# A change to a kernel

A Trainium2 kernel in raw Bass. Each change is traced through the code before it is run; then its result is given, and at the end why.

## The inputs

From the reference program:

~~~python
kernel_name = 'mk_adj_ffn_d1_adj_r2_af7ca8'
~~~

The reference program's inputs, by name, type and shape:

~~~text
x: float32 [16, 512, 128]
adj: int32 [16, 512, 512]
L0_gnn_W: float32 [128, 128]
L0_gnn_a: float32 [1, 256]
L0_ffn_Wr: float32 [128, 8]
L0_ffn_br: float32 [8]
L0_ffn_W1: float32 [8, 128, 256]
L0_ffn_b1: float32 [8, 256]
L0_ffn_W2: float32 [8, 256, 128]
L0_ffn_b2: float32 [8, 128]
L0_ffn_gamma: float32 [128]
L0_ffn_beta: float32 [128]
~~~

## The kernel

This version passes the check below.

~~~python
from contextlib import ExitStack
import concourse.bass as bass
from concourse import mybir
F32 = mybir.dt.float32
BF16 = mybir.dt.bfloat16
I32 = mybir.dt.int32
U32 = mybir.dt.uint32
ALU = mybir.AluOpType
ACT = mybir.ActivationFunctionType
AX_X = mybir.AxisListType.X
P = 128
MASKED = float(2**53)
ALPHA = 0.2
LN_EPS = 1e-5
CAPACITY_FACTOR = 1.25
TOP_K = 2
def batch_at(half, n):
    h = half + n // 2
    return 2 * h + n % 2, h, n % 2
def gat_moe_kernel(nc, x, adj, gnn_w, gnn_a, w_router, b_router, w1, b1, w2, b2, gamma, beta, out):
    B, N, D = x.shape
    E, _, F = w1.shape
    T = N // P
    FC = F // P
    KC = TOP_K * FC
    WHX = D + 2
    BANK = 512
    assert D == P and N == BANK and T * T == 16 and B % 2 == 0 and B >= 8 and KC == 4
    capacity = float(-(-int(B * N * CAPACITY_FACTOR) // E))
    x_dram = x.rearrange("b (p t) d -> b p t d", t=T)
    out_dram = out.rearrange("b (p t) d -> b p t d", t=T)
    adj_dram = adj.rearrange("b (p t) j -> b p t j", t=T)
    with ExitStack() as ctx:
        def sb(name, shape, dt=F32):
            return ctx.enter_context(nc.sbuf_tensor(name, shape, dt))
        def psum(name, shape, dt=F32):
            return ctx.enter_context(nc.psum_tensor(name, shape, dt))
        def sem(name):
            return ctx.enter_context(nc.semaphore(name))
        x_all = sb("x_all", [P, B, T * D])
        x1b_all = sb("x1b_all", [P, B, T * D])
        x2t_all = sb("x2t_all", [P, B, N])
        x2_sum = sb("x2_sum", [P, B])
        ident = sb("ident", [P, P])
        ones = sb("ones", [P, P])
        minus_half = sb("minus_half", [P, T])
        gnn_w_sb = sb("gnn_w_sb", [P, D])
        a_src = sb("a_src", [P, 1])
        a_dst = sb("a_dst", [P, 1])
        a_dst_wide = sb("a_dst_wide", [P, P])
        wh_weights = sb("wh_weights", [P, D + 1])
        dst_weights = sb("dst_weights", [P, P])
        beta_less_one = sb("beta_less_one", [P, D])
        gamma_bc = sb("gamma_bc", [P, D])
        adj_sb = [sb(f"adj_sb{i}", [P, T, N], I32) for i in range(2)]
        mask = sb("mask", [P, T, N], BF16)
        xn = sb("xn", [P, T, D])
        xnt = sb("xnt", [P, N])
        whx = [sb(f"whx{i}", [P, T, WHX]) for i in range(2)]
        masked_dst = sb("masked_dst", [P, T, N])
        leaky = sb("leaky", [P, T, N])
        logit = sb("logit", [P, T, N])
        prob_t = sb("prob_t", [P, T, N])
        dst_max = sb("dst_max", [P, T])
        z_max = sb("z_max", [P, T])
        row_max = sb("row_max", [P, T])
        shift_pos = sb("shift_pos", [P, T])
        shift_neg = sb("shift_neg", [P, T])
        inv_sum = sb("inv_sum", [P, T])
        h_att = sb("h_att", [P, T, D])
        h_exp = sb("h_exp", [P, T * D])
        x1_part = sb("x1_part", [P, T * D])
        x1s = [sb(f"x1s{i}", [P, T * D]) for i in range(2)]
        x2s = [sb(f"x2s{i}", [P, T * D]) for i in range(2)]
        bn1 = sb("bn1", [P, T, 6])
        mv1 = [sb(f"mv1_{i}", [P, T, 2]) for i in range(2)]
        veps1 = sb("veps1", [P, T])
        rstd1 = [sb(f"rstd1_{i}", [P, T]) for i in range(2)]
        mr1 = sb("mr1", [P, T])
        nb1 = [sb(f"nb1_{i}", [P, T]) for i in range(2)]
        bn2 = sb("bn2", [P, T, 6])
        mv2 = [sb(f"mv2_{i}", [P, T, 2]) for i in range(2)]
        nm2 = sb("nm2", [P, T])
        veps2 = sb("veps2", [P, T])
        rstd2 = sb("rstd2", [P, T])
        bn3 = sb("bn3", [P, T, 6])
        mv3 = [sb(f"mv3_{i}", [P, T, 2]) for i in range(2)]
        veps3 = sb("veps3", [P, T])
        rstd3 = [sb(f"rstd3_{i}", [P, T]) for i in range(2)]
        wr_sb = sb("wr_sb", [P, E])
        br_sb = sb("br_sb", [B, E])
        b1_sb = sb("b1_sb", [E, F])
        b2_sb = sb("b2_sb", [E, D])
        expert_iota = sb("expert_iota", [B, E])
        r_logit = sb("r_logit", [B, E])
        r_scaled = sb("r_scaled", [B, E])
        r_exp = sb("r_exp", [B, E])
        r_weight = sb("r_weight", [B, E])
        r_scale = sb("r_scale", [B, E])
        r_s1 = sb("r_s1", [B, 4])
        r_s2 = sb("r_s2", [B, 4])
        top_val = sb("top_val", [B, 8])
        top_idx = sb("top_idx", [B, 8], U32)
        top_idxf = sb("top_idxf", [B, 8])
        top_w = sb("top_w", [B, 4])
        onehot = sb("onehot", [B, TOP_K, E])
        w_dense = sb("w_dense", [B, E])
        w_diag = sb("w_diag", [B, B, TOP_K])
        idx_diag = sb("idx_diag", [B, B, TOP_K])
        onehot_t = sb("onehot_t", [E, B, TOP_K])
        w_dense_t = sb("w_dense_t", [E, B])
        expert_row = sb("expert_row", [1, B * TOP_K], I32)
        gate_bc = sb("gate_bc", [P, B * TOP_K])
        b1_sel = sb("b1_sel", [P, FC, B * TOP_K])
        b2_mix = adj_sb[0][:].rearrange("p t n -> p (t n)").bitcast(F32).rearrange("p (b d) -> p b d", d=D)
        w1s = [sb(f"w1s{i}", [P, TOP_K, F]) for i in range(2)]
        w2r = [sb(f"w2r{i}", [P, TOP_K, FC, D]) for i in range(2)]
        w2s = [sb(f"w2s{i}", [P, TOP_K, FC, D]) for i in range(2)]
        hidden = [masked_dst, leaky]
        spare = [buf[:].rearrange("p t (u n) -> p (t u) n", u=N // P)[:, q * T:(q + 1) * T, :].rearrange("p t d -> p (t d)")
                 for buf in (logit, prob_t) for q in range(T)]
        x2b, zs, out_sb, zg = spare[0:2], spare[2:4], spare[4:6], spare[6]
        banks = psum("banks", [P, 8, BANK])
        tr_ps = banks[:, 0, :]
        dst_ps = banks[:, 1, :]
        wh_ps = banks[:, 2:4, :].rearrange("p b (u n) -> p (b u) n", u=2)
        lt_ps = [banks[:, 4, :], banks[:, 5, :]]
        av_ps = banks[:, 6:8, :].rearrange("p b (u n) -> p (b u) n", u=2)
        r_ps = banks[:, 0, :]
        r2_ps = banks[:, 1, :]
        b2_ps = banks[:, 4:8, :].rearrange("p b (u d) -> p (b u) d", d=D)
        hid_ps = [banks[:, i, :] for i in range(4)]
        y_ps = [banks[:, 4, :], banks[:, 5, :]]
        s_x = [sem("x_loaded0"), sem("x_loaded1")]
        s_adj = [sem("adj_loaded0"), sem("adj_loaded1")]
        s_gw = sem("gnn_weights_loaded")
        s_rw = sem("router_weights_loaded")
        s_gb = sem("gamma_beta_loaded")
        s_const = sem("pool_constants")
        s_ident = sem("identity_zeroed")
        s_dconst = sem("vector_constants")
        s_prep_ps = sem("gnn_weights_in_psum")
        s_prep = sem("gnn_weights_ready")
        s_bn1 = sem("bn1_stats")
        s_mv1 = sem("mean_var1")
        s_pch1 = sem("norm1_chain")
        s_pch2 = sem("norm2_chain")
        s_pch3 = sem("norm3_chain")
        s_rstd1 = sem("rstd1_ready")
        s_xn = sem("xn_ready")
        s_xt_ps = sem("xn_transposed")
        s_xt = sem("xnt_ready")
        s_wh_ps = sem("wh_in_psum")
        s_wh = sem("whx_ready")
        s_dst = sem("dst_in_psum")
        s_mask = sem("mask_ready")
        s_md = sem("masked_dst_ready")
        s_dch = sem("vector_chain")
        s_shift = sem("shifts_ready")
        s_leaky = sem("leaky_ready")
        s_logit = sem("logit_ready")
        s_lt = sem("logits_transposed")
        s_prob = sem("probs_ready")
        s_av = sem("attended")
        s_inv = sem("inverse_sums_ready")
        s_hatt = sem("h_att_ready")
        s_hexp = sem("h_exp_ready")
        s_x1 = sem("x1_ready")
        s_bn2 = sem("bn2_stats")
        s_mv2 = sem("mean_var2")
        s_x2 = sem("x2_ready")
        s_x1b = sem("x1b_ready")
        s_x2t_ps = sem("x2_transposed")
        s_x2t = sem("x2t_ready")
        s_x2k = [sem("x2_kept0"), sem("x2_kept1")]
        s_rps = sem("router_psum")
        s_rdve = sem("router_vector")
        s_ract = sem("router_scalar")
        s_idx = sem("expert_row_ready")
        s_b2mix = sem("b2_mix_ready")
        s_w1 = [sem("w1_loaded0"), sem("w1_loaded1")]
        s_w2r = [sem("w2_loaded0"), sem("w2_loaded1")]
        s_hid_ps = sem("hidden_in_psum")
        s_hid = sem("hidden_ready")
        s_w2 = sem("w2_scaled")
        s_x2b = sem("x2b_ready")
        s_y = sem("y_in_psum")
        s_z = sem("z_ready")
        s_bn3 = sem("bn3_stats")
        s_mv3 = sem("mean_var3")
        s_rstd3 = sem("rstd3_ready")
        s_zg = sem("zg_ready")
        s_o = sem("out_ready")
        s_store = [sem("out_stored0"), sem("out_stored1")]
        def pipeline(engine, step, first, last, lead, lag):
            lo = first + lead + (first + lead) % 2
            hi = last - lag + 1
            hi -= hi % 2
            for i in range(first, lo):
                step(0, i)
            with engine.Fori(lo // 2, hi // 2) as half:
                step(half, 0)
                step(half, 1)
            for i in range(hi, last + 1):
                step(0, i)
        def in_range(half, n):
            return not isinstance(half, int) or 0 <= 2 * half + n < B
        s_met = {e.engine: sem(f"waits_met_{name}") for name, e in
                 (("sync", nc.sync), ("gpsimd", nc.gpsimd), ("vector", nc.vector))}
        router_steps = {}
        FIRST, LAST = -2, B + 1
        LEAD, LAG = 6, 4
        def waits_met(engine):
            engine.sem_inc(s_met[engine.engine], 1)
        block = ctx.enter_context(nc.Block())
        @block.sync
        def _(sp):
            def load_x(half, n):
                b, h, par = batch_at(half, n)
                if not isinstance(half, int) or b >= 2:
                    sp.wait_ge(s_x[par], 16 * h)
                    waits_met(sp)
                sp.dma_start(x_all[:, b, :].rearrange("p (t d) -> p t d", t=T), x_dram[b]).then_inc(s_x[par], 16)
            def load_adj(half, n):
                b, h, par = batch_at(half, n)
                if not isinstance(half, int) or b >= 2:
                    sp.wait_ge(s_mask, b - 1)
                    waits_met(sp)
                sp.dma_start(adj_sb[par][:], adj_dram[b]).then_inc(s_adj[par], 16)
            load_x(0, 0)
            sp.dma_start(gnn_w_sb[:], gnn_w).then_inc(s_gw, 16)
            sp.dma_start(a_src[:], gnn_a[0:1, 0:D].rearrange("a d -> d a")).then_inc(s_gw, 16)
            sp.dma_start(a_dst[:], gnn_a[0:1, D:2 * D].rearrange("a d -> d a")).then_inc(s_gw, 16)
            load_adj(0, 0)
            load_x(0, 1)
            load_adj(0, 1)
            sp.dma_start(beta_less_one[:], beta.rearrange("(a d) -> a d", a=1).to_broadcast([P, D])).then_inc(s_gb, 16)
            sp.dma_start(gamma_bc[:], gamma.rearrange("(a d) -> a d", a=1).to_broadcast([P, D])).then_inc(s_gb, 16)
            sp.dma_start(wr_sb[:], w_router).then_inc(s_rw, 16)
            sp.dma_start(br_sb[:], b_router.rearrange("(a e) -> a e", a=1).to_broadcast([B, E])).then_inc(s_rw, 16)
            sp.dma_start(b1_sb[:], b1).then_inc(s_rw, 16)
            sp.dma_start(b2_sb[:], b2).then_inc(s_rw, 16)
            load_x(0, 2)
            load_x(0, 3)
            def step(half, n):
                if in_range(half, n + 2) and not (isinstance(half, int) and 2 * half + n + 2 < 2):
                    load_adj(half, n + 2)
                if in_range(half, n + 4) and not (isinstance(half, int) and 2 * half + n + 4 < 4):
                    load_x(half, n + 4)
                if in_range(half, n - 2):
                    b, h, par = batch_at(half, n - 2)
                    sp.wait_ge(s_x2, T * b + T)
                    sp.wait_ge(s_x1, 2 * b + 2)
                    waits_met(sp)
                    sp.dma_start(x_all[:, b, :], x2s[par][:]).then_inc(s_x2k[par], 16)
            pipeline(sp, step, FIRST, LAST, LEAD, LAG + 2)
            def load_experts(half, n):
                b, h, par = batch_at(half, n)
                e0 = sp.value_load(expert_row[0:1, bass.ds(b * TOP_K, 1)], min_val=0, max_val=E - 1)
                e1 = sp.value_load(expert_row[0:1, bass.ds(b * TOP_K + 1, 1)], min_val=0, max_val=E - 1)
                if not isinstance(half, int) or b >= 2:
                    sp.wait_ge(s_hid_ps, KC * (b - 1))
                    waits_met(sp)
                for k, e in enumerate((e0, e1)):
                    sp.dma_start(w1s[par][:, k, :], w1[e]).then_inc(s_w1[par], 16)
                if not isinstance(half, int) or b >= 2:
                    sp.wait_ge(s_w2, TOP_K * (b - 1))
                    waits_met(sp)
                for k, e in enumerate((e0, e1)):
                    sp.dma_start(w2r[par][:, k, :, :], w2[e].rearrange("(c p) d -> p c d", p=P)).then_inc(s_w2r[par], 16)
            sp.wait_ge(s_idx, 1)
            load_experts(0, 0)
            load_experts(0, 1)
            def step2(half, n):
                if in_range(half, n + 1) and not (isinstance(half, int) and 2 * half + n + 1 < 2):
                    load_experts(half, n + 1)
            pipeline(sp, step2, 0, B - 2, 4, 1)
        @block.gpsimd
        def _(pool):
            count = [0]
            nc.gpsimd.memset(ident[:], 0.0).then_inc(s_ident, 1)
            pool.wait_ge(s_ident, 1)
            nc.gpsimd.affine_select(out=ident[:], in_=ident[:], compare_op=ALU.not_equal, fill=1.0, base=0,
                                    pattern=[[-1, P]], channel_multiplier=1).then_inc(s_const, 1)
            nc.gpsimd.memset(minus_half[:], -0.5).then_inc(s_const, 1)
            nc.gpsimd.iota(expert_iota[:], pattern=[[1, E]], base=0, channel_multiplier=0,
                           allow_small_or_imprecise_dtypes=True).then_inc(s_const, 1)
            pool.wait_ge(s_const, 3)
            def norm1_scalars(half, n):
                b, h, par = batch_at(half, n)
                base = 3 * b
                if not isinstance(half, int) or b >= 1:
                    pool.wait_ge(s_rstd1, 2 * b)
                if not isinstance(half, int) or b >= 2:
                    pool.wait_ge(s_xn, T * (b - 1))
                pool.wait_ge(s_mv1, T * b + T)
                waits_met(pool)
                nc.gpsimd.tensor_scalar(veps1[:], mv1[par][:, :, 1], LN_EPS, 1.0, ALU.add, ALU.mult).then_inc(s_pch1, 1)
                pool.wait_ge(s_pch1, base + 1)
                nc.gpsimd.tensor_tensor(rstd1[par][:], veps1[:], minus_half[:], ALU.pow).then_inc(s_pch1, 1)
                pool.wait_ge(s_pch1, base + 2)
                nc.gpsimd.tensor_tensor(mr1[:], mv1[par][:, :, 0], rstd1[par][:], ALU.mult).then_inc(s_pch1, 1)
                pool.wait_ge(s_pch1, base + 3)
                waits_met(pool)
                nc.gpsimd.tensor_scalar(nb1[par][:], mr1[:], -1.0, 0.0, ALU.mult, ALU.add).then_inc(s_rstd1, 2)
            def norm2(half, n):
                b, h, par = batch_at(half, n)
                base = 3 * b
                if isinstance(half, int) and b == 0:
                    pool.wait_ge(s_gb, 32)
                    nc.gpsimd.tensor_scalar(beta_less_one[:], beta_less_one[:], -1.0, 1.0, ALU.add,
                                            ALU.mult).then_inc(s_const, 1)
                    pool.wait_ge(s_const, 4)
                if not isinstance(half, int) or b >= 1:
                    pool.wait_ge(s_x2, T * b)
                if not isinstance(half, int) or b >= 2:
                    pool.wait_ge(s_x2t_ps, b - 1)
                    pool.wait_ge(s_x2k[par], 16 * h)
                pool.wait_ge(s_mv2, T * b + T)
                waits_met(pool)
                nc.gpsimd.tensor_scalar(veps2[:], mv2[par][:, :, 1], LN_EPS, 1.0, ALU.add, ALU.mult).then_inc(s_pch2, 1)
                nc.gpsimd.tensor_scalar(nm2[:], mv2[par][:, :, 0], -1.0, 0.0, ALU.mult, ALU.add).then_inc(s_pch2, 1)
                pool.wait_ge(s_pch2, base + 2)
                nc.gpsimd.tensor_tensor(rstd2[:], veps2[:], minus_half[:], ALU.pow).then_inc(s_pch2, 1)
                pool.wait_ge(s_pch2, base + 3)
                waits_met(pool)
                for t in range(T):
                    tile = slice(t * D, (t + 1) * D)
                    nc.gpsimd.tensor_scalar(x2s[par][:, tile], x1s[par][:, tile], nm2[:, t:t + 1], rstd2[:, t:t + 1],
                                            ALU.add, ALU.mult).then_inc(s_x2, 1)
                nc.gpsimd.tensor_tensor(x1b_all[:, b, :].rearrange("p (t d) -> p t d", t=T),
                                        x1s[par][:].rearrange("p (t d) -> p t d", t=T),
                                        beta_less_one[:].unsqueeze(1).to_broadcast([P, T, D]), ALU.add).then_inc(s_x1b, 1)
            def step(half, n):
                if in_range(half, n - 2):
                    norm2(half, n - 2)
                if in_range(half, n + 2):
                    norm1_scalars(half, n + 2)
            pipeline(pool, step, FIRST, LAST, LEAD, LAG)
            def step2(half, n):
                if in_range(half, n):
                    b, h, par = batch_at(half, n)
                    if isinstance(half, int) and b == 0:
                        for q in range(2):
                            pool.wait_ge(s_x2k[q], 16 * (B // 2))
                        pool.wait_ge(s_b2mix, 1)
                    if not isinstance(half, int) or b >= 2:
                        pool.wait_ge(s_z, b - 1)
                    nc.gpsimd.tensor_tensor(x2b[par].rearrange("p (t d) -> p t d", t=T),
                                            x_all[:, b, :].rearrange("p (t d) -> p t d", t=T),
                                            b2_mix[:, b, :].unsqueeze(1).to_broadcast([P, T, D]), ALU.add).then_inc(s_x2b, 1)
                if in_range(half, n - 1):
                    b, h, par = batch_at(half, n - 1)
                    if not isinstance(half, int) or b >= 1:
                        pool.wait_ge(s_rstd3, b)
                    if not isinstance(half, int) or b >= 2:
                        pool.wait_ge(s_o, T * (b - 1))
                    pool.wait_ge(s_mv3, T * b + T)
                    waits_met(pool)
                    nc.gpsimd.tensor_scalar(veps3[:], mv3[par][:, :, 1], LN_EPS, 1.0, ALU.add, ALU.mult).then_inc(s_pch3, 1)
                    pool.wait_ge(s_pch3, b + 1)
                    nc.gpsimd.tensor_tensor(rstd3[par][:], veps3[:], minus_half[:], ALU.pow).then_inc(s_rstd3, 1)
            pipeline(pool, step2, 0, B, 4, 2)
        @block.vector
        def _(dve):
            nc.vector.memset(ones[:], 1.0).then_inc(s_dconst, 1)
            for i in range(2):
                nc.vector.memset(whx[i][:], 1.0).then_inc(s_dconst, 1)
            def stats1_waits(half, n):
                b, h, par = batch_at(half, n)
                dve.wait_ge(s_x[par], 16 * h + 16)
                if not isinstance(half, int) or b >= 1:
                    dve.wait_ge(s_mv1, T * b)
                if not isinstance(half, int) or b >= 2:
                    dve.wait_ge(s_rstd1, 2 * (b - 1))
            def stats1(half, n):
                b, h, par = batch_at(half, n)
                for t in range(T):
                    nc.vector.bn_stats(bn1[:, t, :], x_all[:, b, t * D:(t + 1) * D]).then_inc(s_bn1, 1)
            def aggregate1(half, n):
                b, h, par = batch_at(half, n)
                for t in range(T):
                    nc.vector.bn_aggr(mv1[par][:, t, :], bn1[:, t, :]).then_inc(s_mv1, 1)
            def mask_waits(half, n):
                b, h, par = batch_at(half, n)
                dve.wait_ge(s_adj[par], 16 * h + 16)
                if not isinstance(half, int) or b >= 1:
                    dve.wait_ge(s_md, T * b)
            def make_mask(half, n):
                b, h, par = batch_at(half, n)
                nc.vector.tensor_scalar(mask[:].rearrange("p t (c k) -> p t c k", c=T),
                                        adj_sb[par][:].rearrange("p t (k c) -> p t c k", c=T),
                                        0.0, -MASKED, ALU.is_le, ALU.mult).then_inc(s_mask, 1)
            def masked_max_waits(half, n):
                b, h, par = batch_at(half, n)
                dve.wait_ge(s_mask, b + 1)
                if not isinstance(half, int) or b >= 1:
                    dve.wait_ge(s_logit, T * b)
                    dve.wait_ge(s_leaky, T * b)
                    dve.wait_ge(s_dch, 4 * b)
                dve.wait_ge(s_dst, b + 1)
            def masked_max(half, n):
                for t in range(T):
                    nc.vector.tensor_tensor_reduce(out=masked_dst[:, t, :], in0=mask[:, t, :], in1=dst_ps, scale=1.0,
                                                   scalar=-3e38, op0=ALU.add, op1=ALU.max,
                                                   accum_out=dst_max[:, t:t + 1]).then_inc(s_md, 1)
            def row_bound(half, n):
                b, h, par = batch_at(half, n)
                dve.wait_ge(s_md, T * b + T)
                nc.vector.tensor_tensor(z_max[:], whx[par][:, :, 0], dst_max[:], ALU.add).then_inc(s_dch, 1)
            def row_maximum(half, n):
                b, h, par = batch_at(half, n)
                dve.wait_ge(s_dch, 4 * b + 1)
                nc.vector.scalar_tensor_tensor(out=row_max[:], in0=z_max[:], scalar=ALPHA, in1=z_max[:],
                                               op0=ALU.mult, op1=ALU.max).then_inc(s_dch, 1)
            def shifts(half, n):
                b, h, par = batch_at(half, n)
                src = whx[par][:, :, 0]
                dve.wait_ge(s_dch, 4 * b + 2)
                nc.vector.tensor_tensor(shift_pos[:], src, row_max[:], ALU.subtract).then_inc(s_dch, 1)
                nc.vector.scalar_tensor_tensor(out=shift_neg[:], in0=src, scalar=ALPHA, in1=row_max[:],
                                               op0=ALU.mult, op1=ALU.subtract).then_inc(s_dch, 1)
            def logits(half, n):
                b, h, par = batch_at(half, n)
                dve.wait_ge(s_dch, 4 * b + 4)
                for t in range(T):
                    dve.wait_ge(s_leaky, T * b + t + 1)
                    if not isinstance(half, int) or b >= 1:
                        dve.wait_ge(s_lt, T * (b - 1) + t + 1)
                    nc.vector.scalar_tensor_tensor(out=logit[:, t, :], in0=masked_dst[:, t, :],
                                                   scalar=shift_pos[:, t:t + 1], in1=leaky[:, t, :],
                                                   op0=ALU.add, op1=ALU.max).then_inc(s_logit, 1)
            def inverse_waits(half, n):
                b, h, par = batch_at(half, n)
                if not isinstance(half, int) or b >= 1:
                    dve.wait_ge(s_hatt, T * b)
                dve.wait_ge(s_av, T * b + T)
            def invert_sums(half, n):
                nc.vector.reciprocal(inv_sum[:], av_ps[:, :, D]).then_inc(s_inv, 1)
            def residual1_part(half, n):
                b, h, par = batch_at(half, n)
                dve.wait_ge(s_hatt, T * b + T)
                nc.vector.scalar_tensor_tensor(out=x1_part[:], in0=h_att[:].rearrange("p t d -> p (t d)"), scalar=0.0,
                                               in1=x_all[:, b, :], op0=ALU.max, op1=ALU.add).then_inc(s_x1, 1)
            def residual1(half, n):
                b, h, par = batch_at(half, n)
                dve.wait_ge(s_hexp, b + 1)
                dve.wait_ge(s_x1, 2 * b + 1)
                if not isinstance(half, int) or b >= 2:
                    dve.wait_ge(s_x1b, b - 1)
                    dve.wait_ge(s_bn2, T * (b - 1))
                nc.vector.scalar_tensor_tensor(out=x1s[par][:], in0=h_exp[:], scalar=1.0, in1=x1_part[:],
                                               op0=ALU.min, op1=ALU.add).then_inc(s_x1, 1)
            def stats2(half, n):
                b, h, par = batch_at(half, n)
                dve.wait_ge(s_x1, 2 * b + 2)
                if not isinstance(half, int) or b >= 1:
                    dve.wait_ge(s_mv2, T * b)
                if not isinstance(half, int) or b >= 2:
                    dve.wait_ge(s_x2, T * (b - 1))
                for t in range(T):
                    nc.vector.bn_stats(bn2[:, t, :], x1s[par][:, t * D:(t + 1) * D]).then_inc(s_bn2, 1)
            def aggregate2(half, n):
                b, h, par = batch_at(half, n)
                for t in range(T):
                    nc.vector.bn_aggr(mv2[par][:, t, :], bn2[:, t, :]).then_inc(s_mv2, 1)
            def step(half, n):
                if in_range(half, n):
                    masked_max(half, n)
                if in_range(half, n + 2):
                    stats1_waits(half, n + 2)
                if in_range(half, n):
                    dve.wait_ge(s_wh, batch_at(half, n)[0] + 1)
                if in_range(half, n - 1):
                    inverse_waits(half, n - 1)
                if in_range(half, n + 1):
                    mask_waits(half, n + 1)
                if in_range(half, n):
                    row_bound(half, n)
                if in_range(half, n - 1):
                    invert_sums(half, n - 1)
                if in_range(half, n):
                    row_maximum(half, n)
                if in_range(half, n + 2):
                    stats1(half, n + 2)
                if in_range(half, n):
                    shifts(half, n)
                if in_range(half, n + 1):
                    make_mask(half, n + 1)
                if in_range(half, n - 1):
                    residual1_part(half, n - 1)
                if in_range(half, n):
                    logits(half, n)
                if in_range(half, n - 1):
                    residual1(half, n - 1)
                    stats2(half, n - 1)
                if in_range(half, n + 1):
                    masked_max_waits(half, n + 1)
                if in_range(half, n + 2):
                    dve.wait_ge(s_bn1, T * batch_at(half, n + 2)[0] + T)
                if in_range(half, n - 1):
                    dve.wait_ge(s_bn2, T * batch_at(half, n - 1)[0] + T)
                waits_met(dve)
                if in_range(half, n + 2):
                    aggregate1(half, n + 2)
                if in_range(half, n - 1):
                    aggregate2(half, n - 1)
            pipeline(dve, step, FIRST, LAST, LEAD, LAG)
            rc = [0]
            def link(ins):
                rc[0] += 1
                ins.then_inc(s_rdve, 1)
                dve.wait_ge(s_rdve, rc[0])
            def row_softmax(src, dst, s, n_act):
                link(nc.vector.reduce_max(s[:, 0:1], src, AX_X))
                link(nc.vector.tensor_scalar(s[:, 1:2], s[:, 0:1], -1.0, None, ALU.mult))
                dve.wait_ge(s_ract, n_act)
                link(nc.vector.reduce_sum(s[:, 2:3], r_exp[:], AX_X))
                link(nc.vector.reciprocal(s[:, 3:4], s[:, 2:3]))
                link(nc.vector.tensor_scalar(dst, r_exp[:], s[:, 3:4], None, ALU.mult))
            dve.wait_ge(s_rw, 64)
            dve.wait_ge(s_rps, 1)
            link(nc.vector.scalar_tensor_tensor(out=r_logit[:], in0=r_ps[0:B, 0:E], scalar=1.0 / N, in1=br_sb[:],
                                                op0=ALU.mult, op1=ALU.add))
            row_softmax(r_logit[:], r_weight[:], r_s1, 1)
            dve.wait_ge(s_rps, 2)
            link(nc.vector.tensor_scalar(r_scale[:], r2_ps[0:B, 0:E], float(N), None, ALU.mult))
            link(nc.vector.reciprocal(r_scale[:], r_scale[:]))
            link(nc.vector.tensor_scalar(r_scale[:], r_scale[:], capacity, 1.0, ALU.mult, ALU.min))
            link(nc.vector.tensor_tensor(r_scaled[:], r_weight[:], r_scale[:], ALU.mult))
            row_softmax(r_scaled[:], r_weight[:], r_s2, 2)
            link(nc.vector.max(top_val[:], r_weight[:]))
            link(nc.vector.max_index(top_idx[:], top_val[:], r_weight[:]))
            link(nc.vector.tensor_copy(top_idxf[:], top_idx[:]))
            for k in range(TOP_K):
                link(nc.vector.tensor_scalar(idx_diag[:, :, k], ident[0:B, 0:B], top_idxf[:, k:k + 1], None, ALU.mult))
            router_steps["indexed"] = rc[0]
            link(nc.vector.tensor_tensor(top_w[:, 0:1], top_val[:, 1:2], top_val[:, 0:1], ALU.subtract))
            dve.wait_ge(s_rps, 3)
            nc.vector.tensor_copy(expert_row[:], r2_ps[0:1, 0:B * TOP_K]).then_inc(s_idx, 1)
            dve.wait_ge(s_ract, 3)
            link(nc.vector.tensor_scalar(top_w[:, 0:1], top_w[:, 1:2], 1.0, None, ALU.add))
            link(nc.vector.reciprocal(top_w[:, 2:3], top_w[:, 0:1]))
            link(nc.vector.tensor_tensor(top_w[:, 3:4], top_w[:, 2:3], top_w[:, 1:2], ALU.mult))
            for k in range(TOP_K):
                link(nc.vector.tensor_scalar(onehot[:, k, :], expert_iota[:], top_idxf[:, k:k + 1], None, ALU.is_equal))
                link(nc.vector.tensor_scalar(w_diag[:, :, k], ident[0:B, 0:B], top_w[:, 2 + k:3 + k], None, ALU.mult))
            link(nc.vector.tensor_scalar(w_dense[:], onehot[:, 0, :], top_w[:, 2:3], None, ALU.mult))
            link(nc.vector.scalar_tensor_tensor(out=w_dense[:], in0=onehot[:, 1, :], scalar=top_w[:, 3:4],
                                                in1=w_dense[:], op0=ALU.mult, op1=ALU.add))
            router_ready = rc[0]
            dve.wait_ge(s_rps, 4)
            for k in range(TOP_K):
                link(nc.vector.tensor_copy(onehot_t[:, :, k], r_ps[0:E, 16 * k:16 * k + B]))
            link(nc.vector.tensor_copy(w_dense_t[:], r_ps[0:E, 32:32 + B]))
            link(nc.vector.tensor_copy(gate_bc[:], r_ps[:, 64:64 + B * TOP_K]))
            transposed = rc[0]
            dve.wait_ge(s_rps, 5)
            link(nc.vector.tensor_copy(b1_sel[:], r2_ps[:, 64:64 + FC * B * TOP_K].rearrange("p (c n) -> p c n", c=FC)))
            router_steps["ready"], router_steps["transposed"], router_steps["selected"] = router_ready, transposed, rc[0]
            dve.wait_ge(s_rps, 6)
            nc.vector.tensor_copy(b2_mix[:], b2_ps).then_inc(s_b2mix, 1)
            def scale_w2(half, n):
                b, h, par = batch_at(half, n)
                dve.wait_ge(s_w2r[par], 32 * h + 32)
                if not isinstance(half, int) or b >= 2:
                    dve.wait_ge(s_y, b - 1)
                for k in range(TOP_K):
                    nc.vector.tensor_scalar(w2s[par][:, k], w2r[par][:, k], gate_bc[:, bass.ds(b * TOP_K + k, 1)], None,
                                            ALU.mult).then_inc(s_w2, 1)
            def stats3(half, n):
                b, h, par = batch_at(half, n)
                dve.wait_ge(s_y, b + 1)
                dve.wait_ge(s_x2b, b + 1)
                if not isinstance(half, int) or b >= 2:
                    dve.wait_ge(s_zg, T * (b - 1))
                nc.vector.tensor_tensor(zs[par], y_ps[par], x2b[par], ALU.add).then_inc(s_z, 1)
                dve.wait_ge(s_z, b + 1)
                if not isinstance(half, int) or b >= 1:
                    dve.wait_ge(s_mv3, T * b)
                if not isinstance(half, int) or b >= 2:
                    dve.wait_ge(s_rstd3, b - 1)
                for t in range(T):
                    nc.vector.bn_stats(bn3[:, t, :], zs[par][:, t * D:(t + 1) * D]).then_inc(s_bn3, 1)
                dve.wait_ge(s_bn3, T * b + T)
                waits_met(dve)
                for t in range(T):
                    nc.vector.bn_aggr(mv3[par][:, t, :], bn3[:, t, :]).then_inc(s_mv3, 1)
            def finish(half, n):
                b, h, par = batch_at(half, n)
                dve.wait_ge(s_mv3, T * b + T)
                if not isinstance(half, int) or b >= 1:
                    dve.wait_ge(s_o, T * b)
                for t in range(T):
                    tile = slice(t * D, (t + 1) * D)
                    nc.vector.scalar_tensor_tensor(out=zg[:, tile], in0=zs[par][:, tile], scalar=mv3[par][:, t, 0:1],
                                                   in1=gamma_bc[:], op0=ALU.subtract, op1=ALU.mult).then_inc(s_zg, 1)
                dve.wait_ge(s_rstd3, b + 1)
                if not isinstance(half, int) or b >= 2:
                    dve.wait_ge(s_store[par], 16 * h)
                for t in range(T):
                    tile = slice(t * D, (t + 1) * D)
                    dve.wait_ge(s_zg, T * b + t + 1)
                    nc.vector.scalar_tensor_tensor(out=out_sb[par][:, tile], in0=zg[:, tile],
                                                   scalar=rstd3[par][:, t:t + 1],
                                                   in1=x1b_all[:, b, t * D:(t + 1) * D], op0=ALU.mult,
                                                   op1=ALU.add).then_inc(s_o, 1)
            dve.wait_ge(s_gb, 32)
            dve.wait_ge(s_x1b, B)
            def step2(half, n):
                if in_range(half, n + 1):
                    scale_w2(half, n + 1)
                if in_range(half, n - 1):
                    finish(half, n - 1)
                if in_range(half, n):
                    stats3(half, n)
            scale_w2(0, 0)
            pipeline(dve, step2, 0, B, 4, 2)
        @block.scalar
        def _(act):
            act.wait_ge(s_gw, 48)
            nc.scalar.copy(a_dst_wide[:], a_dst[:, 0:1].to_broadcast([P, P])).then_inc(s_prep, 1)
            act.wait_ge(s_prep_ps, 1)
            nc.scalar.copy(wh_weights[:, 0:D + 1], tr_ps[:, 0:D + 1]).then_inc(s_prep, 1)
            nc.scalar.copy(dst_weights[:], dst_ps[:, 0:P]).then_inc(s_prep, 1)
            def norm1(half, n):
                b, h, par = batch_at(half, n)
                act.wait_ge(s_rstd1, 2 * b + 2)
                if not isinstance(half, int) or b >= 1:
                    act.wait_ge(s_xt_ps, b)
                for t in range(T):
                    nc.scalar.activation(xn[:, t, :], x_all[:, b, t * D:(t + 1) * D], ACT.Identity,
                                         bias=nb1[par][:, t:t + 1], scale=rstd1[par][:, t:t + 1]).then_inc(s_xn, 1)
            def copy_xnt(half, n):
                b, h, par = batch_at(half, n)
                act.wait_ge(s_xt_ps, b + 1)
                if not isinstance(half, int) or b >= 1:
                    act.wait_ge(s_dst, b)
                nc.scalar.copy(xnt[:], tr_ps).then_inc(s_xt, 1)
            def copy_wh(half, n):
                b, h, par = batch_at(half, n)
                act.wait_ge(s_wh_ps, b + 1)
                if isinstance(half, int) and b < 2:
                    act.wait_ge(s_dconst, 3)
                if not isinstance(half, int) or b >= 2:
                    act.wait_ge(s_av, T * (b - 1))
                    act.wait_ge(s_dch, 4 * (b - 1))
                nc.scalar.copy(whx[par][:, :, 0:D + 1], wh_ps[:, :, 0:D + 1]).then_inc(s_wh, 1)
            def leaky_part(half, n):
                b, h, par = batch_at(half, n)
                act.wait_ge(s_dch, 4 * b + 4)
                if not isinstance(half, int) or b >= 1:
                    act.wait_ge(s_logit, T * b)
                for t in range(T):
                    nc.scalar.activation(leaky[:, t, :], masked_dst[:, t, :], ACT.Identity,
                                         bias=shift_neg[:, t:t + 1], scale=ALPHA).then_inc(s_leaky, 1)
            def normalize(half, n):
                b, h, par = batch_at(half, n)
                act.wait_ge(s_inv, b + 1)
                if not isinstance(half, int) or b >= 1:
                    act.wait_ge(s_hexp, b)
                    act.wait_ge(s_x1, 2 * b)
                for t in range(T):
                    nc.scalar.activation(h_att[:, t, :], av_ps[:, t, 0:D], ACT.Copy,
                                         scale=inv_sum[:, t:t + 1]).then_inc(s_hatt, 1)
            def exp_h(half, n):
                b, h, par = batch_at(half, n)
                act.wait_ge(s_hatt, T * b + T)
                if not isinstance(half, int) or b >= 1:
                    act.wait_ge(s_x1, 2 * b)
                nc.scalar.activation(h_exp[:], h_att[:].rearrange("p t d -> p (t d)"), ACT.Exp).then_inc(s_hexp, 1)
            def probs(half, n):
                b, h, par = batch_at(half, n)
                for t in range(T):
                    act.wait_ge(s_lt, T * b + t + 1)
                    if not isinstance(half, int) or b >= 1:
                        act.wait_ge(s_av, T * (b - 1) + t + 1)
                    nc.scalar.activation(prob_t[:, t, :], lt_ps[t % 2], ACT.Exp).then_inc(s_prob, 1)
            def copy_x2t(half, n):
                b, h, par = batch_at(half, n)
                act.wait_ge(s_x2t_ps, b + 1)
                nc.scalar.activation(x2t_all[:, b, :], tr_ps, ACT.Copy,
                                     accum_out=x2_sum[:, bass.ds(b, 1)]).then_inc(s_x2t, 1)
            def step(half, n):
                if in_range(half, n + 1):
                    norm1(half, n + 1)
                if in_range(half, n - 1):
                    normalize(half, n - 1)
                if in_range(half, n + 1):
                    copy_xnt(half, n + 1)
                if in_range(half, n):
                    leaky_part(half, n)
                if in_range(half, n - 1):
                    exp_h(half, n - 1)
                if in_range(half, n + 1):
                    copy_wh(half, n + 1)
                if in_range(half, n):
                    probs(half, n)
                if in_range(half, n - 2):
                    copy_x2t(half, n - 2)
            pipeline(act, step, FIRST, LAST, LEAD, LAG)
            act.wait_ge(s_rdve, 3)
            nc.scalar.activation(r_exp[:], r_logit[:], ACT.Exp, bias=r_s1[:, 1:2]).then_inc(s_ract, 1)
            act.wait_ge(s_rdve, 12)
            nc.scalar.activation(r_exp[:], r_scaled[:], ACT.Exp, bias=r_s2[:, 1:2]).then_inc(s_ract, 1)
            act.wait_ge(s_rdve, router_steps["indexed"] + 1)
            nc.scalar.activation(top_w[:, 1:2], top_w[:, 0:1], ACT.Exp).then_inc(s_ract, 1)
            act.wait_ge(s_ract, 3)
            nc.scalar.activation(r_exp[:], r_logit[:], ACT.Gelu).then_inc(s_ract, 1)
            act.wait_ge(s_rdve, router_steps["selected"])
            def step2(half, n):
                if in_range(half, n):
                    b, h, par = batch_at(half, n)
                    if not isinstance(half, int) or b >= 2:
                        act.wait_ge(s_y, b - 1)
                    for kc in range(KC):
                        k, c = kc // FC, kc % FC
                        act.wait_ge(s_hid_ps, KC * b + kc + 1)
                        nc.scalar.activation(hidden[par][:, kc, :], hid_ps[kc], ACT.Gelu,
                                             bias=b1_sel[:, c, bass.ds(b * TOP_K + k, 1)]).then_inc(s_hid, 1)
                if in_range(half, n - 2):
                    b, h, par = batch_at(half, n - 2)
                    act.wait_ge(s_o, T * b + T)
                    act.dma_start(out_dram[b], out_sb[par].rearrange("p (t d) -> p t d", t=T)).then_inc(s_store[par], 16)
            pipeline(act, step2, 0, B + 1, 4, 2)
            for par in range(2):
                act.wait_ge(s_store[par], 16 * (B // 2))
        @block.tensor
        def _(pe):
            pe.wait_ge(s_const, 1)
            pe.wait_ge(s_gw, 48)
            pe.wait_ge(s_prep, 1)
            nc.tensor.transpose(tr_ps[:, 1:D + 1], gnn_w_sb[:], ident[:])
            nc.tensor.matmul(tr_ps[:, 0:1], gnn_w_sb[:], a_src[:], start=True, stop=True)
            nc.tensor.matmul(dst_ps[:, 0:P], gnn_w_sb[:], a_dst_wide[:], start=True, stop=True).then_inc(s_prep_ps, 1)
            pe.wait_ge(s_prep, 3)
            def transpose_xn(half, n):
                b, h, par = batch_at(half, n)
                if in_range(half, n - 4):
                    pe.wait_ge(s_x2t, b - 3)
                if not isinstance(half, int) or b >= 1:
                    pe.wait_ge(s_xt, b)
                for t in range(T):
                    pe.wait_ge(s_xn, T * b + t + 1)
                    last = nc.tensor.transpose(tr_ps[:, t * P:(t + 1) * P], xn[:, t, :], ident[:])
                last.then_inc(s_xt_ps, 1)
            def project(half, n):
                b, h, par = batch_at(half, n)
                pe.wait_ge(s_xt, b + 1)
                if not isinstance(half, int) or b >= 1:
                    pe.wait_ge(s_wh, b)
                for t in range(T):
                    last = nc.tensor.matmul(wh_ps[:, t, 0:D + 1], xnt[:, t * P:(t + 1) * P], wh_weights[:],
                                            start=True, stop=True)
                last.then_inc(s_wh_ps, 1)
                if not isinstance(half, int) or b >= 1:
                    pe.wait_ge(s_md, T * b)
                nc.tensor.matmul(dst_ps, dst_weights[:], xnt[:], start=True, stop=True).then_inc(s_dst, 1)
            def transpose_x2(half, n):
                b, h, par = batch_at(half, n)
                pe.wait_ge(s_x2, T * b + T)
                if in_range(half, n + 3):
                    pe.wait_ge(s_xt, b + 4)
                elif isinstance(half, int):
                    pe.wait_ge(s_xt, B)
                if not isinstance(half, int) or b >= 1:
                    pe.wait_ge(s_x2t, b)
                for t in range(T):
                    last = nc.tensor.transpose(tr_ps[:, t * P:(t + 1) * P], x2s[par][:, t * D:(t + 1) * D], ident[:])
                last.then_inc(s_x2t_ps, 1)
            def transpose_logits(half, n, t):
                b, h, par = batch_at(half, n)
                pe.wait_ge(s_logit, T * b + t + 1)
                if not isinstance(half, int) or T * b + t >= 2:
                    pe.wait_ge(s_prob, T * b + t - 1)
                for c in range(T):
                    last = nc.tensor.transpose(lt_ps[t % 2][:, c * P:(c + 1) * P], logit[:, t, c * P:(c + 1) * P],
                                               ident[:])
                last.then_inc(s_lt, 1)
            def attend(half, n, t):
                b, h, par = batch_at(half, n)
                pe.wait_ge(s_prob, T * b + t + 1)
                if t == 0:
                    pe.wait_ge(s_wh, b + 1)
                    if not isinstance(half, int) or b >= 1:
                        pe.wait_ge(s_hatt, T * b)
                for c in range(T):
                    last = nc.tensor.matmul(av_ps[:, t, 0:D + 1], prob_t[:, t, c * P:(c + 1) * P],
                                            whx[par][:, c, 1:WHX], start=(c == 0), stop=(c == T - 1))
                last.then_inc(s_av, 1)
            def step(half, n):
                if in_range(half, n + 1):
                    transpose_xn(half, n + 1)
                    project(half, n + 1)
                if in_range(half, n):
                    transpose_logits(half, n, 0)
                    transpose_logits(half, n, 1)
                if in_range(half, n - 2):
                    transpose_x2(half, n - 2)
                if in_range(half, n):
                    for t in range(T):
                        if t + 2 < T:
                            transpose_logits(half, n, t + 2)
                        attend(half, n, t)
            pipeline(pe, step, FIRST, LAST, LEAD, LAG)
            pe.wait_ge(s_x2t, B)
            pe.wait_ge(s_rw, 64)
            nc.tensor.matmul(r_ps[0:B, 0:E], x2_sum[:], wr_sb[:], start=True, stop=True).then_inc(s_rps, 1)
            pe.wait_ge(s_rdve, 6)
            nc.tensor.matmul(r2_ps[0:B, 0:E], ones[0:B, 0:B], r_weight[:], start=True, stop=True).then_inc(s_rps, 1)
            pe.wait_ge(s_rdve, router_steps["indexed"])
            nc.tensor.matmul(r2_ps[0:1, 0:B * TOP_K], ones[0:B, 0:1], idx_diag[:].rearrange("b c k -> b (c k)"),
                             start=True, stop=True).then_inc(s_rps, 1)
            pe.wait_ge(s_rdve, router_steps["ready"])
            for k in range(TOP_K):
                nc.tensor.transpose(r_ps[0:E, 16 * k:16 * k + B], onehot[:, k, :], ident[0:B, 0:B])
            nc.tensor.transpose(r_ps[0:E, 32:32 + B], w_dense[:], ident[0:B, 0:B])
            nc.tensor.matmul(r_ps[:, 64:64 + B * TOP_K], ones[0:B, :], w_diag[:].rearrange("b c k -> b (c k)"),
                             start=True, stop=True).then_inc(s_rps, 1)
            pe.wait_ge(s_rdve, router_steps["transposed"])
            oh = onehot_t[:].rearrange("e b k -> e (b k)")
            for c in range(FC):
                last = nc.tensor.matmul(r2_ps[:, 64 + c * B * TOP_K:64 + (c + 1) * B * TOP_K],
                                        b1_sb[:, c * P:(c + 1) * P], oh, start=True, stop=True)
            last.then_inc(s_rps, 1)
            pe.wait_ge(s_rdve, router_steps["selected"])
            def hidden_part(half, n):
                b, h, par = batch_at(half, n)
                pe.wait_ge(s_w1[par], 32 * h + 32)
                for kc in range(KC):
                    k, c = kc // FC, kc % FC
                    if not isinstance(half, int) or b >= 1:
                        pe.wait_ge(s_hid, KC * (b - 1) + kc + 1)
                    nc.tensor.matmul(hid_ps[kc], w1s[par][:, k, c * P:(c + 1) * P], x2t_all[:, b, :],
                                     start=True, stop=True).then_inc(s_hid_ps, 1)
            def out_part(half, n):
                b, h, par = batch_at(half, n)
                pe.wait_ge(s_hid, KC * b + KC)
                pe.wait_ge(s_w2, TOP_K * b + TOP_K)
                if isinstance(half, int) and b == 0:
                    pe.wait_ge(s_b2mix, 1)
                if not isinstance(half, int) or b >= 2:
                    pe.wait_ge(s_z, b - 1)
                for t in range(T):
                    for kc in range(KC):
                        last = nc.tensor.matmul(y_ps[par][:, t * D:(t + 1) * D], hidden[par][:, kc, t * P:(t + 1) * P],
                                                w2s[par][:, kc // FC, kc % FC, :], start=(kc == 0), stop=(kc == KC - 1))
                last.then_inc(s_y, 1)
            hidden_part(0, 0)
            pe.wait_ge(s_hatt, T * B)
            for b in range(B):
                last = nc.tensor.matmul(b2_ps[:, b, :], w_dense_t[:, b:b + 1].to_broadcast([E, P]), b2_sb[:],
                                        start=True, stop=True)
            last.then_inc(s_rps, 1)
            def step2(half, n):
                if in_range(half, n + 1):
                    hidden_part(half, n + 1)
                if in_range(half, n):
                    out_part(half, n)
            pipeline(pe, step2, 0, B - 1, 4, 2)
_INS = ['x', 'adj', 'L0_gnn_W', 'L0_gnn_a', 'L0_ffn_Wr', 'L0_ffn_br', 'L0_ffn_W1', 'L0_ffn_b1', 'L0_ffn_W2', 'L0_ffn_b2',
        'L0_ffn_gamma', 'L0_ffn_beta']
_OUTS = [((16, 512, 128), 'float32')]
def kernel(**inputs):
    import numpy as _np
    import concourse.bacc as _bacc
    from concourse import mybir as _mybir
    from concourse.bass_utils import run_bass_kernel_spmd as _run
    nc = _bacc.Bacc("TRN2", target_bir_lowering=False, num_devices=1)
    arrays, args = {}, []
    for name in _INS:
        a = _np.ascontiguousarray(inputs[name])
        arrays[f"in_{name}_dram"] = a
        args.append(nc.dram_tensor(f"in_{name}_dram", a.shape, _mybir.dt.from_np(a.dtype), kind="ExternalInput").ap())
    for i, (shape, dtype) in enumerate(_OUTS):
        dt = _mybir.dt.from_np(_np.dtype(dtype))
        args.append(nc.dram_tensor(f"out_{i}_dram", shape, dt, kind="ExternalOutput").ap())
    gat_moe_kernel(nc, *args)
    r = _run(nc, [arrays], core_ids=[0])
    return r.results[0]["out_0_dram"]
~~~

## The check

Each version is built for the chip and then run in the instruction-level simulator with its race detector on. The run must end, and the outputs must be finite and agree with the reference within bounds. A version can fail by a data race, a semaphore race, a deadlock, NaN or inf, wrong values, a read of memory that it has not written, or a refusal by the build. The simulator fills memory that was never written with NaN and refuses most reads of bytes that still belong to an earlier tile.

## Change 1, to the kernel above

~~~diff
--- before.py
+++ after.py
@@ -14,6 +14,7 @@
 LN_EPS = 1e-5
 CAPACITY_FACTOR = 1.25
 TOP_K = 2
+KEEP_WARM = 4
 def batch_at(half, n):
     h = half + n // 2
     return 2 * h + n % 2, h, n % 2
@@ -746,9 +747,11 @@
                 last.then_inc(s_xt_ps, 1)
             def project(half, n):
                 b, h, par = batch_at(half, n)
+                if not isinstance(half, int) or b >= 1:
+                    pe.wait_ge(s_wh, b)
+                for _ in range(KEEP_WARM):
+                    nc.tensor.matmul(wh_ps[:, T - 1, 0:P], ident[:], dst_weights[:], start=True, stop=True)
                 pe.wait_ge(s_xt, b + 1)
-                if not isinstance(half, int) or b >= 1:
-                    pe.wait_ge(s_wh, b)
                 for t in range(T):
                     last = nc.tensor.matmul(wh_ps[:, t, 0:D + 1], xnt[:, t * P:(t + 1) * P], wh_weights[:],
                                             start=True, stop=True)
~~~

### Trace

1. The diff, hunk by hunk.
 - Hunk 1 adds the constant `KEEP_WARM = 4`.
 - Hunk 2, in `project` on the tensor queue, moves `pe.wait_ge(s_wh, b)` ahead of `pe.wait_ge(s_xt, b + 1)`. Between them it adds four matmuls into `wh_ps[:, T - 1, 0:P]` with stationary `ident` and moving `dst_weights`, each `start=True, stop=True`, with no increment.

2. Shapes and place. N = 512 and P = 128, so T = 4. `wh_ps` is `banks[:, 2:4, :]` split with u=2: each slot is 256 fp32, and t = 3 is the second half of bank 3. Columns 0:128 of that slot are 512 bytes in one bank. `ident` is [128,128] F32 and `dst_weights` is [128,128] F32; contraction 128, output 128 partitions by 128 columns. The operands are legal: SBUF in, fp32 PSUM out.

3. Are the operands written before the first read? `ident` is finished by `affine_select(...).then_inc(s_const, 1)`. The tensor engine opens with `pe.wait_ge(s_const, 1)`. The increments on `s_const` are affine_select, memset and iota, all on the Pool queue; the first of them is affine_select, though eight cores finish separately and the count goes up only on a complete instruction. The existing transpose of `gnn_w_sb` reads `ident` after the same wait. `dst_weights` is written by `nc.scalar.copy(dst_weights[:], dst_ps[:, 0:P]).then_inc(s_prep, 1)`, the third increment of `s_prep`; the scalar queue is strict FIFO, and `pe.wait_ge(s_prep, 3)` stands before the pipeline. Both are covered.

4. Who else touches banks 2 and 3 in the first phase? Scalar reads in `copy_wh`: `nc.scalar.copy(whx[par][:, :, 0:D + 1], wh_ps[:, :, 0:D + 1]).then_inc(s_wh, 1)`. The only other writers are the `project` matmuls. `hid_ps` uses banks 2 and 3 later, in phase two, after the pipeline.

5. First trip, b = 0: `isinstance(half, int)` with b = 0 gives no s_wh wait; nothing has read the bank, and no earlier reader exists. The preparatory PSUM work is in banks 0 and 1. Middle trip, b = 5: `s_wh >= 5` means copy_wh of batches 0..4 has completed, so the read of bank 3 for batch 4 is over. The new matmuls then write. copy_wh of batch 5 waits `act.wait_ge(s_wh_ps, b + 1)` = 6, incremented by the last real matmul of batch 5, which is behind the new matmuls on the same queue; matmuls complete in program order, so the read sees them finished. Last trip, b = 15: `s_wh >= 15`, likewise.

6. Does moving the wait make a cycle? `s_wh >= b` comes from copy_wh(b-1), run in scalar step n = b-2, before norm1(b) in step b-1. The old position asked for both waits before the matmuls with nothing between them, so the set of conditions blocking the queue is the same. The increments for either come from scalar, and neither needs the new matmuls. No circular wait arises.

7. Does the first_mm clear harm an open group? Each write clears bank 3's bits over four quadrants. Slots 2 and 3 share bank 3, but the real matmuls each use `start=True, stop=True` with one contraction pass, so nothing accumulates there. An open group would be `av_ps`, banks 6 and 7: untouched.

8. Do the junk values survive? The real t = 3 matmul writes `wh_ps[:, 3, 0:D + 1]`, columns 0..128, with `start=True`, overwriting columns 0..127. copy_wh reads only 0:D+1 = 129 columns, all rewritten. The junk equals ident.T @ dst_weights, finite.

9. Write after write among the five matmuls into one slot: same queue, same full-array tile, in issue order. The Trainium skill states that matmuls start and complete in program order, so PSUM writes land in issue order; different row tiles are not involved.

10. Does the semaphore race detector see something new? No increments are added. The s_wh wait value is unchanged, and its increments come from scalar alone, in order. The new matmuls' read of `ident` and `dst_weights` meets no later writer: `ident` is only read afterwards, `dst_weights` likewise. `xnt` is still read after `s_xt >= b + 1`.

11. Dynamic loop: the added code uses no register offsets, and `half` appears only in the condition. LEAD makes every loop trip have b >= 1 in project, so the wait is present.

12. Weighing. The riskiest access is the new write to bank 3 against scalar's copy_wh of the previous batch; the moved `pe.wait_ge(s_wh, b)` closes it, and `s_wh_ps` behind the real matmuls closes the other side. The forecast is a pass.

Verdict before the run: it passes the check (chance of passing: 96 in 100).

### Result

The version passed the check.

## Why change 1 passed

A near version failed with a data race:

~~~text
PsumBankConflict: PSUM bank conflict (core 0): DVE READ(banks) and the earlier PE WRITE(banks) both use PSUM bank 7, partitions 0-31, and nothing orders them: the earlier instruction is PE instruction #81 and engine DVE is only synchronized with PE instructions through #69.
Prior Instruction I-2974 :  PE Matmult out=[dt.float32@banks_set+3970:[[4096, 128], [1, 126]]] in=[dt.float32@dst_weights_set:[[128, 128], [1, 126]], dt.float32@ident_set:[[128, 128], [1, 128]]] start_tensor_calc=True stop_tensor_calc=True tile_size=(128, 128) tile_position=(0, 0) 
[cut]
~~~

From that version to this one:

~~~diff
--- before.py
+++ after.py
@@ -15,4 +15,5 @@
 CAPACITY_FACTOR = 1.25
 TOP_K = 2
+KEEP_WARM = 4
 def batch_at(half, n):
     h = half + n // 2
@@ -126,5 +127,4 @@
         wh_ps = banks[:, 2:4, :].rearrange("p b (u n) -> p (b u) n", u=2)
         lt_ps = [banks[:, 4, :], banks[:, 5, :]]
-        idle_ps = banks[:, 7, BANK - P + 2:BANK]
         av_ps = banks[:, 6:8, :].rearrange("p b (u n) -> p (b u) n", u=2)
         r_ps = banks[:, 0, :]
@@ -736,7 +736,4 @@
             nc.tensor.matmul(dst_ps[:, 0:P], gnn_w_sb[:], a_dst_wide[:], start=True, stop=True).then_inc(s_prep_ps, 1)
             pe.wait_ge(s_prep, 3)
-            def keep_warm():
-                for _ in range(8):
-                    nc.tensor.matmul(idle_ps, ident[:], dst_weights[:, 0:P - 2], start=True, stop=True)
             def transpose_xn(half, n):
                 b, h, par = batch_at(half, n)
@@ -751,7 +748,9 @@
             def project(half, n):
                 b, h, par = batch_at(half, n)
+                if not isinstance(half, int) or b >= 1:
+                    pe.wait_ge(s_wh, b)
+                for _ in range(KEEP_WARM):
+                    nc.tensor.matmul(wh_ps[:, T - 1, 0:P], ident[:], dst_weights[:], start=True, stop=True)
                 pe.wait_ge(s_xt, b + 1)
-                if not isinstance(half, int) or b >= 1:
-                    pe.wait_ge(s_wh, b)
                 for t in range(T):
                     last = nc.tensor.matmul(wh_ps[:, t, 0:D + 1], xnt[:, t * P:(t + 1) * P], wh_weights[:],
@@ -796,5 +795,4 @@
                 if in_range(half, n + 1):
                     transpose_xn(half, n + 1)
-                    keep_warm()
                     project(half, n + 1)
                 if in_range(half, n):
~~~

The risk is four unconsumed matmuls written into a PSUM bank that another engine reads. They target `wh_ps[:, T - 1, 0:P]`, bank 3. In the pipeline phase its only reader is the scalar `copy_wh`. The moved `pe.wait_ge(s_wh, b)` now stands before them, so the reads for batches 0 to b-1 have finished. For batch b, `copy_wh` waits `s_wh_ps` at b + 1, incremented by the last real matmul. That one is later on the tensor queue, and the Trainium skill's TensorE page says matmuls complete in program order. The real t = 3 matmul rewrites columns 0 to 128, covering the junk.

The near version wrote `idle_ps`, bank 7 from column 386 (7 × 512 + 386 = 3970, as the message prints), with no wait in `keep_warm`. The vector read is likely `invert_sums`, `av_ps[:, :, D]`, whose bank 7 columns are 128 and 384. The bytes are disjoint, yet the message reports the bank: PE #81 wrote, and the vector engine was synchronized only through #69. Its `s_av` wait covers the attends, not the idle matmuls issued after them. The deciding rule is in the message and in the skill's PSUM page: order by bank and quadrant, not by address. The chip result of the passing version is not run.

The trace in hindsight. Step 5 decided it, with step 4 naming the reader of bank 3; the cause is right. Two statements are false. Step 3: "The increments on `s_const` are affine_select, memset and iota" omits a fourth, the `beta_less_one` `tensor_scalar` in `norm2`; the wait for 1 is unaffected. Step 11: "`half` appears only in the condition" is untrue, since the moved wait's value b is `2 * h + n % 2` with `h = half + n // 2`; the first loop trip calls `project` with b = 5, so the wait is present. The result settles, for the simulator, the doubts on the cycle, the race detector and the junk values. No step rested on left-out lines.

To carry over. When filler matmuls are added, list every other engine that reads or writes the target PSUM bank, not just the target columns, and check that the filler is ordered after that engine's earlier accesses, here by a wait, and that its later accesses are ordered after the filler, here by a wait met only by a later matmul.
